# Deeper software pipeline for the attention and batch-norm kernel: finer input loads, re-lagged stages, PE warm-up, shortened statistics tail

A Trainium2 kernel in raw Bass, reviewed for correctness before it was run.

## The reference

~~~python
import numpy as np
import jax
import jax.numpy as jnp
def _softmax(x, axis=-1):
    return jax.nn.softmax(x, axis=axis)
def _gelu(x):
    return jax.nn.gelu(x, approximate=True)
def _silu(x):
    return jax.nn.silu(x)
def _sigmoid(x):
    return jax.nn.sigmoid(x)
def _layernorm(x, axis=-1, eps=1e-05):
    m = jnp.mean(x, axis=axis, keepdims=True)
    v = jnp.var(x, axis=axis, keepdims=True)
    return (x - m) / jnp.sqrt(v + eps)
def _scatter_add(tgt, idx, src, axis=0):
    return tgt.at[idx].add(src)
def _segment_sum(src, seg, n):
    return jax.ops.segment_sum(src, seg, n)
kernel_name = 'mk_conv_seq_d1_conv_nchw512_r4_563306'
def setup_inputs(seed: int=0):
    np.random.seed(seed)
    _w = jnp.asarray
    def _rec_inputs():
        import jax
        import jax.numpy as jnp
        _gk = jax.random.key(seed)
        x = -0.000125 + 0.9999 * jax.random.normal(jax.random.fold_in(_gk, 1), (16, 128, 16, 16), jnp.float32)
        return x
    x = _rec_inputs()
    def _L0_conv_setup():
        import jax, jax.numpy as jnp
        import numpy as np
        B, C, H, W, HEADS = (16, 128, 16, 16, 8)
        EPS = 1e-05
        key = jax.random.key(seed)
        ks = jax.random.split(key, 5)
        s = C ** (-0.5)
        return {'x': jax.random.normal(ks[0], (B, C, H, W), dtype=jnp.float32), 'Wq': jax.random.normal(ks[1], (C, C), dtype=jnp.float32) * s, 'Wk': jax.random.normal(ks[2], (C, C), dtype=jnp.float32) * s, 'Wv': jax.random.normal(ks[3], (C, C), dtype=jnp.float32) * s, 'Wo': jax.random.normal(ks[4], (C, C), dtype=jnp.float32) * s, 'gamma': jnp.ones((C,), dtype=jnp.float32), 'beta': jnp.zeros((C,), dtype=jnp.float32)}
    _L0_conv_all = _L0_conv_setup()
    _L0_conv_in = {k: v for k, v in _L0_conv_all.items() if k in ('Wq', 'Wk', 'Wv', 'Wo', 'gamma', 'beta')}
    del _L0_conv_all
    return {'x': x, 'L0_conv_Wq': _L0_conv_in['Wq'], 'L0_conv_Wk': _L0_conv_in['Wk'], 'L0_conv_Wv': _L0_conv_in['Wv'], 'L0_conv_Wo': _L0_conv_in['Wo'], 'L0_conv_gamma': _L0_conv_in['gamma'], 'L0_conv_beta': _L0_conv_in['beta']}
def reference(x, L0_conv_Wq, L0_conv_Wk, L0_conv_Wv, L0_conv_Wo, L0_conv_gamma, L0_conv_beta):
    import jax
    import jax.numpy as jnp
    def _L0_conv_ref(x, Wq, Wk, Wv, Wo, gamma, beta):
        import jax, jax.numpy as jnp
        import numpy as np
        B, C, H, W, HEADS = (16, 128, 16, 16, 8)
        EPS = 1e-05
        Bb, Cc, Hh, Ww = x.shape
        d = Cc // HEADS
        n = Hh * Ww
        def proj(Wt):
            return jnp.einsum('oc,bchw->bohw', Wt, x).reshape(Bb, HEADS, d, n)
        q = proj(Wq)
        k = proj(Wk)
        v = proj(Wv)
        k = jax.nn.softmax(k, axis=-2)
        context = jnp.einsum('bhdn,bhen->bhde', k, v)
        out = jnp.einsum('bhdn,bhde->bhen', q, context)
        out = out.reshape(Bb, Cc, Hh, Ww)
        out = jnp.einsum('oc,bchw->bohw', Wo, out)
        y = out + x
        mean = jnp.mean(y, axis=(0, 2, 3), keepdims=True)
        var = jnp.var(y, axis=(0, 2, 3), keepdims=True)
        yn = (y - mean) * jax.lax.rsqrt(var + EPS)
        return yn * gamma[None, :, None, None] + beta[None, :, None, None]
    def _gn(v, G=32, eps=1e-05):
        B_, C_, H_, W_ = v.shape
        g = v.reshape(B_, G, C_ // G, H_, W_)
        m = jnp.mean(g, axis=(2, 3, 4), keepdims=True)
        s = jnp.var(g, axis=(2, 3, 4), keepdims=True)
        return ((g - m) / jnp.sqrt(s + eps)).reshape(v.shape)
    def _ln_c(v, eps=1e-06):
        m = jnp.mean(v, axis=1, keepdims=True)
        s = jnp.var(v, axis=1, keepdims=True)
        return (v - m) / jnp.sqrt(s + eps)
    def _ln_t(v, eps=1e-05):
        m = jnp.mean(v, axis=-1, keepdims=True)
        s = jnp.var(v, axis=-1, keepdims=True)
        return (v - m) / jnp.sqrt(s + eps)
    def _to_tokens(v):
        B_, C_, H_, W_ = v.shape
        return v.reshape(B_, C_, H_ * W_).transpose(0, 2, 1)
    def _from_tokens(t, like):
        B_, C_, H_, W_ = like.shape
        return t.transpose(0, 2, 1).reshape(B_, C_, H_, W_)
    x = _L0_conv_ref(x, L0_conv_Wq, L0_conv_Wk, L0_conv_Wv, L0_conv_Wo, L0_conv_gamma, L0_conv_beta)
    return x
_drawn_inputs = setup_inputs
def setup_inputs(seed=0):
    import zlib
    import numpy as np
    out = dict(_drawn_inputs(seed))
    spreads = {'L0_conv_gamma': (1.0, 0.2), 'L0_conv_beta': (0.0, 0.1)}
    factors = {}
    for name, (base, spread) in spreads.items():
        noise = np.random.default_rng([zlib.crc32(name.encode()), seed]).standard_normal(out[name].shape)
        drawn = base * np.exp(spread * noise) if base else spread * noise
        out[name] = jnp.asarray(drawn.astype(out[name].dtype))
    for name, factor in factors.items():
        out[name] = (out[name] * factor).astype(out[name].dtype)
    return out
~~~

## The kernel before

This version passed the check below.

~~~python
from contextlib import ExitStack
import concourse.bass as bass
from concourse import mybir
ALU = mybir.AluOpType
ACT = mybir.ActivationFunctionType
AX = mybir.AxisListType
F32 = mybir.dt.float32
F32R = mybir.dt.float32r
BF16 = mybir.dt.bfloat16
B = 16
C = 128
N = 256
HEADS = 8
D = C // HEADS
CH = N // 128
PAIRS = B // 2
PN = 2 * N
EPS = 1e-5
def attention_batchnorm(nc: bass.Bass, x, w, affine, out):
    with ExitStack() as ctx:
        def sb(name, shape, dt=F32):
            return ctx.enter_context(nc.sbuf_tensor(name, shape, dt))
        def ps(name, shape, dt=F32):
            return ctx.enter_context(nc.psum_tensor(name, shape, dt))
        def sem(name):
            return ctx.enter_context(nc.semaphore(name))
        w_sb = sb("w_sb", [C, 4 * C])
        wkv = w_sb[:, 0:2 * C]
        wq = w_sb[:, 2 * C:3 * C]
        woT = w_sb[:, 3 * C:4 * C]
        wkv_hi = sb("wkv_hi", [C, 2 * C], F32R)
        wkv_lo = sb("wkv_lo", [C, 2 * C], F32R)
        head_mask = sb("head_mask", [C, C])
        identity = sb("identity", [C, 2, C], BF16)
        gamma_beta = sb("gamma_beta", [C, 2])
        x_sb = sb("x_sb", [C, PAIRS, PN])
        y_sb = sb("y_sb", [C, PAIRS, PN])
        x_hi = sb("x_hi", [C, PAIRS, PN], F32R)
        x_lo = sb("x_lo", [C, PAIRS, PN], F32R)
        k_max = sb("k_max", [128, PAIRS, 2 * CH * HEADS])
        probs = sb("probs", [128, PAIRS, 2 * CH, C])
        k_sum = sb("k_sum", [128, PAIRS, 2 * CH * HEADS])
        k_inv = sb("k_inv", [128, PAIRS, 2 * CH * HEADS])
        v_sb = sb("v_sb", [128, PAIRS, 2 * CH, C])
        ct_sb = sb("ct_sb", [C, PAIRS, 2, C])
        u_sb = sb("u_sb", [C, PAIRS, 2 * C])
        a_hi = sb("a_hi", [C, PAIRS, 2 * C], F32R)
        a_lo = sb("a_lo", [C, PAIRS, 2 * C], F32R)
        stats = sb("stats", [C, PAIRS * 6])
        mean_var = sb("mean_var", [C, 2])
        var_eps = sb("var_eps", [C, 1])
        std = sb("std", [C, 1])
        rstd = sb("rstd", [C, 1])
        scale = sb("scale", [C, 1])
        mean_scale = sb("mean_scale", [C, 1])
        shift = sb("shift", [C, 1])
        kv_ps = ps("kv_ps", [128, 2, 2 * CH, 2 * C])
        ct_ps = ps("ct_ps", [C, 512])
        u_ps = ps("u_ps", [C, 512])
        a_ps = ps("a_ps", [C, 512])
        y_ps = ps("y_ps", [C, PN])
        w_landed = sem("w_landed")
        affine_landed = sem("affine_landed")
        x_landed = [sem(f"x_landed{i}") for i in range(4)]
        mask_zeroed = sem("mask_zeroed")
        consts_ready = sem("consts_ready")
        w_hi_ready = sem("w_hi_ready")
        w_lo_ready = sem("w_lo_ready")
        x_hi_ready = sem("x_hi_ready")
        x_lo_ready = sem("x_lo_ready")
        kv_ready = sem("kv_ready")
        max_ready = sem("max_ready")
        shift_ready = sem("shift_ready")
        exp_ready = sem("exp_ready")
        sum_ready = sem("sum_ready")
        inv_ready = sem("inv_ready")
        probs_ready = sem("probs_ready")
        v_ready = sem("v_ready")
        ct_ready = sem("ct_ready")
        ct_masked = sem("ct_masked")
        u_ready = sem("u_ready")
        u_copied = sem("u_copied")
        a_ready = sem("a_ready")
        a_hi_ready = sem("a_hi_ready")
        a_lo_ready = sem("a_lo_ready")
        y_ready = sem("y_ready")
        y_copied = sem("y_copied")
        y_counted = sem("y_counted")
        final_step = sem("final_step")
        std_ready = sem("std_ready")
        affine_ready = sem("affine_ready")
        out_by_vector = sem("out_by_vector")
        out_by_scalar = sem("out_by_scalar")
        stored = sem("stored")
        PIECES = [(0, 1), (1, 2), (2, 4), (4, 8)]
        x_view = x_sb[:, :, :].rearrange("c p (b n) -> c (p b) n", n=N)
        y_view = y_sb[:, :, :].rearrange("c p (b n) -> c (p b) n", n=N)
        LAST_OF_VECTOR = {0: 1, 1: 2, 3: 3, 4: 4, 6: 5}
        LAST_OF_SCALAR = {2: 1, 5: 2, 7: 3}
        def run_slots(*stages):
            for t in range(-1, PAIRS + 5):
                for stage, lag in stages:
                    if 0 <= t - lag < PAIRS:
                        stage(t - lag)
        block = ctx.enter_context(nc.Block())
        @block.sync
        def _(sp):
            sp.dma_start(x_view[:, 0:2, :], x[0:2].rearrange("b c n -> c b n")).then_inc(x_landed[0], 16)
            sp.dma_start(w_sb[:, :], w).then_inc(w_landed, 16)
            for i, (lo, hi) in enumerate(PIECES[1:], 1):
                sp.dma_start(x_view[:, 2 * lo:2 * hi, :],
                             x[2 * lo:2 * hi].rearrange("b c n -> c b n")).then_inc(x_landed[i], 16)
            sp.dma_start(gamma_beta[:, :], affine).then_inc(affine_landed, 16)
            for p in range(PAIRS):
                if p in LAST_OF_VECTOR:
                    sp.wait_ge(out_by_vector, LAST_OF_VECTOR[p])
                else:
                    sp.wait_ge(out_by_scalar, LAST_OF_SCALAR[p])
                sp.dma_start(out[2 * p:2 * p + 2].rearrange("b c n -> c b n"),
                             y_view[:, 2 * p:2 * p + 2, :]).then_inc(stored, 16)
            sp.wait_ge(stored, 16 * PAIRS)
        @block.gpsimd
        def _(pool):
            nc.gpsimd.memset(head_mask[:, :], 1.0).then_inc(mask_zeroed, 1)
            nc.gpsimd.memset(identity[:, :, :], 0.0).then_inc(mask_zeroed, 1)
            pool.wait_ge(mask_zeroed, 2)
            blocks = head_mask[:, :].rearrange("p (h d) -> p h d", d=D)
            nc.gpsimd.affine_select(out=blocks, in_=blocks, compare_op=ALU.is_ge, fill=0.0, base=0,
                                    pattern=[[-D, HEADS], [0, D]], channel_multiplier=1).then_inc(mask_zeroed, 1)
            pool.wait_ge(mask_zeroed, 3)
            nc.gpsimd.affine_select(out=blocks, in_=blocks, compare_op=ALU.is_ge, fill=0.0, base=D - 1,
                                    pattern=[[D, HEADS], [0, D]], channel_multiplier=-1).then_inc(consts_ready, 1)
            nc.gpsimd.affine_select(out=identity[:, :, :], in_=identity[:, :, :], compare_op=ALU.not_equal,
                                    fill=1.0, base=0, pattern=[[0, 2], [-1, C]],
                                    channel_multiplier=1).then_inc(consts_ready, 1)
            def split_lo(p):
                pool.wait_ge(x_hi_ready, p + 1)
                nc.gpsimd.tensor_tensor(x_lo[:, p, :], x_sb[:, p, :], x_hi[:, p, :].bitcast(F32),
                                        ALU.subtract).then_inc(x_lo_ready, 1)
            def normalise(p):
                pool.wait_ge(inv_ready, p + 1)
                inv = k_inv[:, p, :].rearrange("n (g o) -> n g o", o=1).to_broadcast([128, 2 * CH * HEADS, D])
                heads = probs[:, p].rearrange("n g (h d) -> n (g h) d", d=D)
                nc.gpsimd.tensor_tensor(heads, heads, inv, ALU.mult).then_inc(probs_ready, 1)
            run_slots((normalise, 1), (split_lo, -1))
        @block.scalar
        def _(act):
            def split_hi(p):
                for i, (lo, hi) in enumerate(PIECES):
                    if p == lo:
                        act.wait_ge(x_landed[i], 16)
                nc.scalar.activation(x_hi[:, p, :], x_sb[:, p, :], ACT.Copy).then_inc(x_hi_ready, 1)
            def exponentials(p):
                act.wait_ge(shift_ready, p + 1)
                nc.scalar.activation(probs[:, p], probs[:, p], ACT.Exp).then_inc(exp_ready, 1)
            def copy_values(p):
                nc.scalar.activation(v_sb[:, p], kv_ps[:, p % 2, :, C:2 * C], ACT.Copy).then_inc(v_ready, 1)
            def copy_u(p):
                act.wait_ge(u_ready, p + 1)
                nc.scalar.activation(u_sb[:, p, :], u_ps[:, 0:2 * C], ACT.Copy).then_inc(u_copied, 1)
            def split_a_hi(p):
                act.wait_ge(a_ready, p + 1)
                nc.scalar.activation(a_hi[:, p, :], a_ps[:, 0:2 * C], ACT.Copy).then_inc(a_hi_ready, 1)
            def copy_y(p):
                act.wait_ge(y_ready, p + 1)
                nc.scalar.activation(y_sb[:, p, :], y_ps[:, :], ACT.Copy).then_inc(y_copied, 1)
            run_slots((exponentials, 1), (copy_y, 4), (copy_values, 1), (copy_u, 2), (split_hi, -1), (split_a_hi, 2))
            act.wait_ge(final_step, 2)
            nc.scalar.activation(std[:, :], var_eps[:, :], ACT.Sqrt).then_inc(std_ready, 1)
            act.wait_ge(affine_ready, 1)
            for p in LAST_OF_SCALAR:
                seg = y_sb[:, p, :]
                nc.scalar.activation(seg, seg, ACT.Identity, bias=shift[:, 0:1],
                                     scale=scale[:, 0:1]).then_inc(out_by_scalar, 1)
        @block.vector
        def _(dve):
            dve.wait_ge(w_landed, 16)
            nc.vector.tensor_copy(wkv_hi[:, :], wkv).then_inc(w_hi_ready, 1)
            dve.wait_ge(w_hi_ready, 1)
            nc.vector.tensor_tensor(wkv_lo[:, :], wkv, wkv_hi[:, :].bitcast(F32), ALU.subtract).then_inc(w_lo_ready, 1)
            def shift_keys(p):
                keys = kv_ps[:, p % 2, :, 0:C].rearrange("n g (h d) -> n g h d", d=D)
                dve.wait_ge(kv_ready, p + 1)
                nc.vector.tensor_reduce(k_max[:, p, :], keys, AX.X, ALU.max).then_inc(max_ready, 1)
                dve.wait_ge(max_ready, p + 1)
                largest = k_max[:, p, :].rearrange("n (g h o) -> n g h o", g=2 * CH, o=1)
                nc.vector.tensor_tensor(probs[:, p].rearrange("n g (h d) -> n g h d", d=D), keys,
                                        largest.to_broadcast([128, 2 * CH, HEADS, D]),
                                        ALU.subtract).then_inc(shift_ready, 1)
            def sum_heads(p):
                dve.wait_ge(exp_ready, p + 1)
                nc.vector.tensor_reduce(k_sum[:, p, :], probs[:, p].rearrange("n g (h d) -> n (g h) d", d=D),
                                        AX.X, ALU.add).then_inc(sum_ready, 1)
                dve.wait_ge(sum_ready, p + 1)
                nc.vector.reciprocal(k_inv[:, p, :], k_sum[:, p, :]).then_inc(inv_ready, 1)
            def mask_context(p):
                dve.wait_ge(ct_ready, p + 1)
                if p == 0:
                    dve.wait_ge(consts_ready, 2)
                nc.vector.tensor_tensor(ct_sb[:, p], ct_ps[:, 0:2 * C].rearrange("e (b d) -> e b d", b=2),
                                        head_mask[:, :].rearrange("e (o d) -> e o d", o=1).to_broadcast([C, 2, C]),
                                        ALU.mult).then_inc(ct_masked, 1)
            def split_a_lo(p):
                dve.wait_ge(a_hi_ready, p + 1)
                nc.vector.tensor_tensor(a_lo[:, p, :], a_ps[:, 0:2 * C], a_hi[:, p, :].bitcast(F32),
                                        ALU.subtract).then_inc(a_lo_ready, 1)
            def count_y(p):
                dve.wait_ge(y_copied, p + 1)
                nc.vector.bn_stats(stats[:, p * 6:(p + 1) * 6], y_sb[:, p, :]).then_inc(y_counted, 1)
            run_slots((sum_heads, 1), (mask_context, 2), (count_y, 4), (shift_keys, 0), (split_a_lo, 2))
            dve.wait_ge(y_counted, PAIRS)
            nc.vector.bn_aggr(mean_var[:, :], stats[:, :]).then_inc(final_step, 1)
            dve.wait_ge(final_step, 1)
            nc.vector.tensor_scalar(var_eps[:, :], mean_var[:, 1:2], EPS, None, ALU.add).then_inc(final_step, 1)
            dve.wait_ge(std_ready, 1)
            nc.vector.reciprocal(rstd[:, :], std[:, :]).then_inc(final_step, 1)
            dve.wait_ge(final_step, 3)
            dve.wait_ge(affine_landed, 16)
            nc.vector.tensor_tensor(scale[:, :], rstd[:, :], gamma_beta[:, 0:1], ALU.mult).then_inc(final_step, 1)
            dve.wait_ge(final_step, 4)
            nc.vector.tensor_tensor(mean_scale[:, :], mean_var[:, 0:1], scale[:, :], ALU.mult).then_inc(final_step, 1)
            dve.wait_ge(final_step, 5)
            nc.vector.tensor_tensor(shift[:, :], gamma_beta[:, 1:2], mean_scale[:, :],
                                    ALU.subtract).then_inc(affine_ready, 1)
            dve.wait_ge(affine_ready, 1)
            dve.wait_ge(y_copied, PAIRS)
            for p in LAST_OF_VECTOR:
                seg = y_sb[:, p, :]
                nc.vector.tensor_scalar(seg, seg, scale[:, 0:1], shift[:, 0:1], ALU.mult,
                                        ALU.add).then_inc(out_by_vector, 1)
        @block.tensor
        def _(pe):
            def project(p, image):
                if image == 0:
                    pe.wait_ge(x_hi_ready, p + 1)
                    if p >= 2:
                        pe.wait_ge(v_ready, p - 1)
                    if p == 0:
                        pe.wait_ge(w_lo_ready, 1)
                    pe.wait_ge(x_lo_ready, p + 1)
                for g in range(CH * image, CH * image + CH):
                    px = slice(g * 128, (g + 1) * 128)
                    kv = kv_ps[:, p % 2, g, :]
                    nc.tensor.matmul(kv, x_hi[:, p, px], wkv_hi[:, :], start=True, stop=False)
                    nc.tensor.matmul(kv, x_hi[:, p, px], wkv_lo[:, :], start=False, stop=False)
                    last = nc.tensor.matmul(kv, x_lo[:, p, px], wkv_hi[:, :], start=False, stop=True)
                if image == 1:
                    last.then_inc(kv_ready, 1)
            def context(p):
                pe.wait_ge(probs_ready, p + 1)
                pe.wait_ge(v_ready, p + 1)
                if p >= 1:
                    pe.wait_ge(ct_masked, p)
                for image in range(2):
                    for g in range(CH):
                        last = nc.tensor.matmul(ct_ps[:, image * C:(image + 1) * C], v_sb[:, p, image * CH + g, :],
                                                probs[:, p, image * CH + g, :], start=(g == 0), stop=(g == CH - 1))
                last.then_inc(ct_ready, 1)
            def times_wo(p):
                pe.wait_ge(ct_masked, p + 1)
                if p >= 1:
                    pe.wait_ge(u_copied, p)
                for image in range(2):
                    last = nc.tensor.matmul(u_ps[:, image * C:(image + 1) * C], ct_sb[:, p, image, :], woT,
                                            start=True, stop=True)
                last.then_inc(u_ready, 1)
            def times_wq(p):
                if p >= 1:
                    pe.wait_ge(a_lo_ready, p)
                if p == 0:
                    pe.wait_ge(consts_ready, 2)
                nc.tensor.matmul(a_ps[:, 0:2 * C], identity[:, 0, :], identity[:, :, :].rearrange("c b o -> c (b o)"),
                                 start=True, stop=False)
                pe.wait_ge(u_copied, p + 1)
                nc.tensor.matmul(a_ps[:, 0:2 * C], wq, u_sb[:, p, :], start=False, stop=True).then_inc(a_ready, 1)
            def apply(p):
                pe.wait_ge(a_hi_ready, p + 1)
                if p >= 1:
                    pe.wait_ge(y_copied, p)
                pe.wait_ge(a_lo_ready, p + 1)
                for image in range(2):
                    y = y_ps[:, image * N:(image + 1) * N]
                    cols, px = slice(image * C, (image + 1) * C), slice(image * N, (image + 1) * N)
                    nc.tensor.matmul(y, a_hi[:, p, cols], x_hi[:, p, px], start=True, stop=False)
                    nc.tensor.matmul(y, a_hi[:, p, cols], x_lo[:, p, px], start=False, stop=False)
                    last = nc.tensor.matmul(y, a_lo[:, p, cols], x_hi[:, p, px], start=False, stop=True)
                last.then_inc(y_ready, 1)
            run_slots((context, 2), (lambda p: project(p, 0), 0), (times_wo, 2), (lambda p: project(p, 1), 0),
                      (times_wq, 2), (apply, 3))
def kernel(x, L0_conv_Wq, L0_conv_Wk, L0_conv_Wv, L0_conv_Wo, L0_conv_gamma, L0_conv_beta):
    import numpy as np
    import concourse.bacc as bacc
    from concourse.bass_utils import run_bass_kernel_spmd
    x = np.asarray(x)
    shape = x.shape
    arrays = {
        "x_dram": np.ascontiguousarray(x).reshape(B, C, N),
        "w_dram": np.concatenate([np.asarray(L0_conv_Wk).T, np.asarray(L0_conv_Wv).T,
                                  np.asarray(L0_conv_Wq), np.asarray(L0_conv_Wo).T], axis=1),
        "affine_dram": np.stack([np.asarray(L0_conv_gamma), np.asarray(L0_conv_beta)], axis=1),
    }
    nc = bacc.Bacc("TRN2", target_bir_lowering=False, num_devices=1)
    args = [nc.dram_tensor(n, a.shape, mybir.dt.from_np(a.dtype), kind="ExternalInput").ap()
            for n, a in arrays.items()]
    args.append(nc.dram_tensor("out_dram", (B, C, N), F32, kind="ExternalOutput").ap())
    attention_batchnorm(nc, *args)
    result = run_bass_kernel_spmd(nc, [arrays], core_ids=[0])
    return result.results[0]["out_dram"].reshape(shape)
~~~

## The change

The change aims to start the PE sooner and keep it busy. Weights and x arrive in smaller pieces, the first pair is split into high and low parts image by image (the low part on the Vector engine), and ten dummy matmuls warm the array. Stage lags are widened so that each engine finds its inputs ready. The tail reads the last pair straight from PSUM, folds epsilon into the Sqrt bias, fuses the shift computation and issues stores in uneven pieces.

~~~diff
--- before.py
+++ after.py
@@ -45,24 +45,27 @@
         ct_sb = sb("ct_sb", [C, PAIRS, 2, C])
         u_sb = sb("u_sb", [C, PAIRS, 2 * C])
         a_hi = sb("a_hi", [C, PAIRS, 2 * C], F32R)
         a_lo = sb("a_lo", [C, PAIRS, 2 * C], F32R)
+        warm = sb("warm", [C, 512], BF16)
         stats = sb("stats", [C, PAIRS * 6])
         mean_var = sb("mean_var", [C, 2])
-        var_eps = sb("var_eps", [C, 1])
+        eps = sb("eps", [C, 1])
         std = sb("std", [C, 1])
         rstd = sb("rstd", [C, 1])
         scale = sb("scale", [C, 1])
-        mean_scale = sb("mean_scale", [C, 1])
         shift = sb("shift", [C, 1])
         kv_ps = ps("kv_ps", [128, 2, 2 * CH, 2 * C])
         ct_ps = ps("ct_ps", [C, 512])
         u_ps = ps("u_ps", [C, 512])
         a_ps = ps("a_ps", [C, 512])
         y_ps = ps("y_ps", [C, PN])
-        w_landed = sem("w_landed")
+        wkv_landed = sem("wkv_landed")
+        wqo_landed = sem("wqo_landed")
+        warm_set = sem("warm_set")
+        eps_set = sem("eps_set")
         affine_landed = sem("affine_landed")
-        x_landed = [sem(f"x_landed{i}") for i in range(4)]
+        x_landed = [sem(f"x_landed{i}") for i in range(5)]
         mask_zeroed = sem("mask_zeroed")
         consts_ready = sem("consts_ready")
         w_hi_ready = sem("w_hi_ready")
         w_lo_ready = sem("w_lo_ready")
@@ -85,41 +88,48 @@
         a_lo_ready = sem("a_lo_ready")
         y_ready = sem("y_ready")
         y_copied = sem("y_copied")
         y_counted = sem("y_counted")
-        final_step = sem("final_step")
+        aggregated = sem("aggregated")
+        rstd_ready = sem("rstd_ready")
+        scale_ready = sem("scale_ready")
+        shift_final = sem("shift_final")
         std_ready = sem("std_ready")
-        affine_ready = sem("affine_ready")
         out_by_vector = sem("out_by_vector")
         out_by_scalar = sem("out_by_scalar")
         stored = sem("stored")
-        PIECES = [(0, 1), (1, 2), (2, 4), (4, 8)]
+        PIECES = [(0, 1), (1, 2), (2, 4), (4, 8), (8, 16)]
         x_view = x_sb[:, :, :].rearrange("c p (b n) -> c (p b) n", n=N)
         y_view = y_sb[:, :, :].rearrange("c p (b n) -> c (p b) n", n=N)
-        LAST_OF_VECTOR = {0: 1, 1: 2, 3: 3, 4: 4, 6: 5}
-        LAST_OF_SCALAR = {2: 1, 5: 2, 7: 3}
+        y_all = y_sb[:, :, :].rearrange("c p n -> c (p n)")
+        BY_VECTOR = [(0, N), (N, PN), (PN, 2 * PN), (3 * PN, 4 * PN), (4 * PN, 5 * PN), (5 * PN, 6 * PN)]
+        BY_SCALAR = [2, 7, 6]
+        STORES = [(0, 1, 1, 0), (1, 4, 3, 0), (4, 6, 0, 1), (6, 8, 4, 0), (8, 12, 6, 0), (12, 16, 0, 3)]
+        LAG_C, LAG_A, LAG_Y = 3, 4, 5
+        WARM_UP = 10
+        AHEAD = 2
+        POOL_AHEAD = 2
         def run_slots(*stages):
-            for t in range(-1, PAIRS + 5):
+            for t in range(-2, PAIRS + 6):
                 for stage, lag in stages:
                     if 0 <= t - lag < PAIRS:
                         stage(t - lag)
         block = ctx.enter_context(nc.Block())
         @block.sync
         def _(sp):
-            sp.dma_start(x_view[:, 0:2, :], x[0:2].rearrange("b c n -> c b n")).then_inc(x_landed[0], 16)
-            sp.dma_start(w_sb[:, :], w).then_inc(w_landed, 16)
-            for i, (lo, hi) in enumerate(PIECES[1:], 1):
-                sp.dma_start(x_view[:, 2 * lo:2 * hi, :],
-                             x[2 * lo:2 * hi].rearrange("b c n -> c b n")).then_inc(x_landed[i], 16)
+            sp.dma_start(w_sb[:, 0:2 * C], w[:, 0:2 * C]).then_inc(wkv_landed, 16)
+            for i, (lo, hi) in enumerate(PIECES):
+                sp.dma_start(x_view[:, lo:hi, :], x[lo:hi].rearrange("b c n -> c b n")).then_inc(x_landed[i], 16)
+                if i == 2:
+                    sp.dma_start(w_sb[:, 2 * C:4 * C], w[:, 2 * C:4 * C]).then_inc(wqo_landed, 16)
             sp.dma_start(gamma_beta[:, :], affine).then_inc(affine_landed, 16)
-            for p in range(PAIRS):
-                if p in LAST_OF_VECTOR:
-                    sp.wait_ge(out_by_vector, LAST_OF_VECTOR[p])
-                else:
-                    sp.wait_ge(out_by_scalar, LAST_OF_SCALAR[p])
-                sp.dma_start(out[2 * p:2 * p + 2].rearrange("b c n -> c b n"),
-                             y_view[:, 2 * p:2 * p + 2, :]).then_inc(stored, 16)
-            sp.wait_ge(stored, 16 * PAIRS)
+            for lo, hi, vector_steps, scalar_steps in STORES:
+                if vector_steps:
+                    sp.wait_ge(out_by_vector, vector_steps)
+                if scalar_steps:
+                    sp.wait_ge(out_by_scalar, scalar_steps)
+                sp.dma_start(out[lo:hi].rearrange("b c n -> c b n"), y_view[:, lo:hi, :]).then_inc(stored, 16)
+            sp.wait_ge(stored, 16 * len(STORES))
         @block.gpsimd
         def _(pool):
             nc.gpsimd.memset(head_mask[:, :], 1.0).then_inc(mask_zeroed, 1)
             nc.gpsimd.memset(identity[:, :, :], 0.0).then_inc(mask_zeroed, 1)
@@ -133,24 +143,32 @@
             nc.gpsimd.affine_select(out=identity[:, :, :], in_=identity[:, :, :], compare_op=ALU.not_equal,
                                     fill=1.0, base=0, pattern=[[0, 2], [-1, C]],
                                     channel_multiplier=1).then_inc(consts_ready, 1)
             def split_lo(p):
-                pool.wait_ge(x_hi_ready, p + 1)
+                pool.wait_ge(x_hi_ready, 2 * p + 2)
                 nc.gpsimd.tensor_tensor(x_lo[:, p, :], x_sb[:, p, :], x_hi[:, p, :].bitcast(F32),
-                                        ALU.subtract).then_inc(x_lo_ready, 1)
+                                        ALU.subtract).then_inc(x_lo_ready, 2)
             def normalise(p):
                 pool.wait_ge(inv_ready, p + 1)
                 inv = k_inv[:, p, :].rearrange("n (g o) -> n g o", o=1).to_broadcast([128, 2 * CH * HEADS, D])
                 heads = probs[:, p].rearrange("n g (h d) -> n (g h) d", d=D)
                 nc.gpsimd.tensor_tensor(heads, heads, inv, ALU.mult).then_inc(probs_ready, 1)
-            run_slots((normalise, 1), (split_lo, -1))
+            for p in range(1, POOL_AHEAD):
+                split_lo(p)
+            run_slots((normalise, 0), (lambda p: split_lo(p) if p >= POOL_AHEAD else None, -AHEAD))
         @block.scalar
         def _(act):
             def split_hi(p):
                 for i, (lo, hi) in enumerate(PIECES):
-                    if p == lo:
+                    if lo == 2 * p:
                         act.wait_ge(x_landed[i], 16)
-                nc.scalar.activation(x_hi[:, p, :], x_sb[:, p, :], ACT.Copy).then_inc(x_hi_ready, 1)
+                nc.scalar.activation(x_hi[:, p, :], x_sb[:, p, :], ACT.Copy).then_inc(x_hi_ready, 2)
+            for image in range(2):
+                act.wait_ge(x_landed[image], 16)
+                px = slice(image * N, (image + 1) * N)
+                nc.scalar.activation(x_hi[:, 0, px], x_sb[:, 0, px], ACT.Copy).then_inc(x_hi_ready, 1)
+            for p in range(1, AHEAD):
+                split_hi(p)
             def exponentials(p):
                 act.wait_ge(shift_ready, p + 1)
                 nc.scalar.activation(probs[:, p], probs[:, p], ACT.Exp).then_inc(exp_ready, 1)
             def copy_values(p):
@@ -163,35 +181,48 @@
                 nc.scalar.activation(a_hi[:, p, :], a_ps[:, 0:2 * C], ACT.Copy).then_inc(a_hi_ready, 1)
             def copy_y(p):
                 act.wait_ge(y_ready, p + 1)
                 nc.scalar.activation(y_sb[:, p, :], y_ps[:, :], ACT.Copy).then_inc(y_copied, 1)
-            run_slots((exponentials, 1), (copy_y, 4), (copy_values, 1), (copy_u, 2), (split_hi, -1), (split_a_hi, 2))
-            act.wait_ge(final_step, 2)
-            nc.scalar.activation(std[:, :], var_eps[:, :], ACT.Sqrt).then_inc(std_ready, 1)
-            act.wait_ge(affine_ready, 1)
-            for p in LAST_OF_SCALAR:
-                seg = y_sb[:, p, :]
-                nc.scalar.activation(seg, seg, ACT.Identity, bias=shift[:, 0:1],
-                                     scale=scale[:, 0:1]).then_inc(out_by_scalar, 1)
+            def copy_y_but_last(p):
+                if p < PAIRS - 1:
+                    copy_y(p)
+            run_slots((split_a_hi, LAG_A), (copy_u, LAG_C), (exponentials, 0), (copy_y_but_last, LAG_Y), (copy_values, 0),
+                      (lambda p: split_hi(p) if p >= AHEAD else None, -AHEAD))
+            act.wait_ge(aggregated, 1)
+            nc.scalar.activation(std[:, :], mean_var[:, 1:2], ACT.Sqrt, bias=eps[:, 0:1]).then_inc(std_ready, 1)
+            act.wait_ge(shift_final, 1)
+            for p in BY_SCALAR:
+                nc.scalar.activation(y_sb[:, p, :], y_sb[:, p, :] if p < PAIRS - 1 else y_ps[:, :], ACT.Identity,
+                                     bias=shift[:, 0:1], scale=scale[:, 0:1]).then_inc(out_by_scalar, 1)
         @block.vector
         def _(dve):
-            dve.wait_ge(w_landed, 16)
+            nc.vector.memset(warm[:, :], 0.0).then_inc(warm_set, 1)
+            nc.vector.memset(eps[:, :], EPS).then_inc(eps_set, 1)
+            dve.wait_ge(wkv_landed, 16)
             nc.vector.tensor_copy(wkv_hi[:, :], wkv).then_inc(w_hi_ready, 1)
             dve.wait_ge(w_hi_ready, 1)
             nc.vector.tensor_tensor(wkv_lo[:, :], wkv, wkv_hi[:, :].bitcast(F32), ALU.subtract).then_inc(w_lo_ready, 1)
+            for image in range(2):
+                dve.wait_ge(x_hi_ready, image + 1)
+                px = slice(image * N, (image + 1) * N)
+                nc.vector.tensor_tensor(x_lo[:, 0, px], x_sb[:, 0, px], x_hi[:, 0, px].bitcast(F32),
+                                        ALU.subtract).then_inc(x_lo_ready, 1)
+            def keys(p):
+                return kv_ps[:, p % 2, :, 0:C].rearrange("n g (h d) -> n g h d", d=D)
+            def largest_keys(p):
+                dve.wait_ge(kv_ready, p + 1)
+                nc.vector.tensor_reduce(k_max[:, p, :], keys(p), AX.X, ALU.max).then_inc(max_ready, 1)
             def shift_keys(p):
-                keys = kv_ps[:, p % 2, :, 0:C].rearrange("n g (h d) -> n g h d", d=D)
-                dve.wait_ge(kv_ready, p + 1)
-                nc.vector.tensor_reduce(k_max[:, p, :], keys, AX.X, ALU.max).then_inc(max_ready, 1)
                 dve.wait_ge(max_ready, p + 1)
                 largest = k_max[:, p, :].rearrange("n (g h o) -> n g h o", g=2 * CH, o=1)
-                nc.vector.tensor_tensor(probs[:, p].rearrange("n g (h d) -> n g h d", d=D), keys,
+                nc.vector.tensor_tensor(probs[:, p].rearrange("n g (h d) -> n g h d", d=D), keys(p),
                                         largest.to_broadcast([128, 2 * CH, HEADS, D]),
                                         ALU.subtract).then_inc(shift_ready, 1)
             def sum_heads(p):
                 dve.wait_ge(exp_ready, p + 1)
                 nc.vector.tensor_reduce(k_sum[:, p, :], probs[:, p].rearrange("n g (h d) -> n (g h) d", d=D),
                                         AX.X, ALU.add).then_inc(sum_ready, 1)
+            def invert_sums(p):
                 dve.wait_ge(sum_ready, p + 1)
                 nc.vector.reciprocal(k_inv[:, p, :], k_sum[:, p, :]).then_inc(inv_ready, 1)
             def mask_context(p):
                 dve.wait_ge(ct_ready, p + 1)
@@ -204,41 +235,43 @@
                 dve.wait_ge(a_hi_ready, p + 1)
                 nc.vector.tensor_tensor(a_lo[:, p, :], a_ps[:, 0:2 * C], a_hi[:, p, :].bitcast(F32),
                                         ALU.subtract).then_inc(a_lo_ready, 1)
             def count_y(p):
-                dve.wait_ge(y_copied, p + 1)
-                nc.vector.bn_stats(stats[:, p * 6:(p + 1) * 6], y_sb[:, p, :]).then_inc(y_counted, 1)
-            run_slots((sum_heads, 1), (mask_context, 2), (count_y, 4), (shift_keys, 0), (split_a_lo, 2))
+                if p < PAIRS - 1:
+                    dve.wait_ge(y_copied, p + 1)
+                else:
+                    dve.wait_ge(y_ready, p + 1)
+                nc.vector.bn_stats(stats[:, p * 6:(p + 1) * 6], y_sb[:, p, :] if p < PAIRS - 1 else y_ps[:, :]
+                                   ).then_inc(y_counted, 1)
+            run_slots((largest_keys, 0), (mask_context, LAG_C), (shift_keys, 0), (split_a_lo, LAG_A), (count_y, LAG_Y + 1),
+                      (sum_heads, 0), (invert_sums, 0))
             dve.wait_ge(y_counted, PAIRS)
-            nc.vector.bn_aggr(mean_var[:, :], stats[:, :]).then_inc(final_step, 1)
-            dve.wait_ge(final_step, 1)
-            nc.vector.tensor_scalar(var_eps[:, :], mean_var[:, 1:2], EPS, None, ALU.add).then_inc(final_step, 1)
+            nc.vector.bn_aggr(mean_var[:, :], stats[:, :]).then_inc(aggregated, 1)
             dve.wait_ge(std_ready, 1)
-            nc.vector.reciprocal(rstd[:, :], std[:, :]).then_inc(final_step, 1)
-            dve.wait_ge(final_step, 3)
+            nc.vector.reciprocal(rstd[:, :], std[:, :]).then_inc(rstd_ready, 1)
+            dve.wait_ge(rstd_ready, 1)
             dve.wait_ge(affine_landed, 16)
-            nc.vector.tensor_tensor(scale[:, :], rstd[:, :], gamma_beta[:, 0:1], ALU.mult).then_inc(final_step, 1)
-            dve.wait_ge(final_step, 4)
-            nc.vector.tensor_tensor(mean_scale[:, :], mean_var[:, 0:1], scale[:, :], ALU.mult).then_inc(final_step, 1)
-            dve.wait_ge(final_step, 5)
-            nc.vector.tensor_tensor(shift[:, :], gamma_beta[:, 1:2], mean_scale[:, :],
-                                    ALU.subtract).then_inc(affine_ready, 1)
-            dve.wait_ge(affine_ready, 1)
-            dve.wait_ge(y_copied, PAIRS)
-            for p in LAST_OF_VECTOR:
-                seg = y_sb[:, p, :]
+            nc.vector.tensor_tensor(scale[:, :], rstd[:, :], gamma_beta[:, 0:1], ALU.mult).then_inc(scale_ready, 1)
+            dve.wait_ge(scale_ready, 1)
+            nc.vector.scalar_tensor_tensor(out=shift[:, :], in0=mean_var[:, 0:1], scalar=scale[:, 0:1],
+                                           in1=gamma_beta[:, 1:2], op0=ALU.mult, op1=ALU.subtract,
+                                           reverse1=True).then_inc(shift_final, 1)
+            dve.wait_ge(shift_final, 1)
+            dve.wait_ge(y_copied, PAIRS - 1)
+            for lo, hi in BY_VECTOR:
+                seg = y_all[:, lo:hi]
                 nc.vector.tensor_scalar(seg, seg, scale[:, 0:1], shift[:, 0:1], ALU.mult,
                                         ALU.add).then_inc(out_by_vector, 1)
         @block.tensor
         def _(pe):
             def project(p, image):
+                pe.wait_ge(x_hi_ready, 2 * p + image + 1)
                 if image == 0:
-                    pe.wait_ge(x_hi_ready, p + 1)
                     if p >= 2:
                         pe.wait_ge(v_ready, p - 1)
                     if p == 0:
                         pe.wait_ge(w_lo_ready, 1)
-                    pe.wait_ge(x_lo_ready, p + 1)
+                pe.wait_ge(x_lo_ready, 2 * p + image + 1)
                 for g in range(CH * image, CH * image + CH):
                     px = slice(g * 128, (g + 1) * 128)
                     kv = kv_ps[:, p % 2, g, :]
                     nc.tensor.matmul(kv, x_hi[:, p, px], wkv_hi[:, :], start=True, stop=False)
@@ -256,8 +289,10 @@
                         last = nc.tensor.matmul(ct_ps[:, image * C:(image + 1) * C], v_sb[:, p, image * CH + g, :],
                                                 probs[:, p, image * CH + g, :], start=(g == 0), stop=(g == CH - 1))
                 last.then_inc(ct_ready, 1)
             def times_wo(p):
+                if p == 0:
+                    pe.wait_ge(wqo_landed, 16)
                 pe.wait_ge(ct_masked, p + 1)
                 if p >= 1:
                     pe.wait_ge(u_copied, p)
                 for image in range(2):
@@ -284,10 +319,13 @@
                     nc.tensor.matmul(y, a_hi[:, p, cols], x_hi[:, p, px], start=True, stop=False)
                     nc.tensor.matmul(y, a_hi[:, p, cols], x_lo[:, p, px], start=False, stop=False)
                     last = nc.tensor.matmul(y, a_lo[:, p, cols], x_hi[:, p, px], start=False, stop=True)
                 last.then_inc(y_ready, 1)
-            run_slots((context, 2), (lambda p: project(p, 0), 0), (times_wo, 2), (lambda p: project(p, 1), 0),
-                      (times_wq, 2), (apply, 3))
+            pe.wait_ge(warm_set, 1)
+            for _ in range(WARM_UP):
+                nc.tensor.matmul(y_ps[:, :], warm[:, 0:C], warm[:, :], start=True, stop=True)
+            run_slots((lambda p: project(p, 0), 0), (lambda p: project(p, 1), 0), (context, LAG_C), (times_wq, LAG_A),
+                      (times_wo, LAG_C), (apply, LAG_Y))
 def kernel(x, L0_conv_Wq, L0_conv_Wk, L0_conv_Wv, L0_conv_Wo, L0_conv_gamma, L0_conv_beta):
     import numpy as np
     import concourse.bacc as bacc
     from concourse.bass_utils import run_bass_kernel_spmd
~~~

## The check

The check is the build for the chip, then a run in the instruction-level simulator with its race detector on. The run must end, and the outputs must be finite and agree with the reference within bounds. The ways it can end:

A. it passes
B. a data race: two accesses to the same memory (SBUF, PSUM or DRAM) that nothing orders, a PSUM bank conflict among them
C. a semaphore race: a wait that different increments can meet, or an increment or clear that is not ordered with a wait and can change what the wait sees
D. deadlock or hang: instructions wait on each other for ever, whether the build finds the cycle, the simulator stops, or the run times out
E. NaN or inf turns up in an output or on the way
F. wrong values: finite, but they differ from the reference by more than the check allows
G. a read of memory that was never written or still holds another tile's data, or an access out of bounds
H. the build refuses the kernel: no space, an operand or instruction that the hardware rules do not allow, or a check of the builder such as low-precision accumulation
I. the chip stops the program with an error

## The review, before the run

**Split of x, the riskiest area.** `x_hi_ready` is raised only by ACT: +1, +1 for the two images of pair 0, then +2 per pair, 16 in all. Waits of `2 * p + image + 1` and `2 * p + 2` match that.

`x_lo_ready` now has two producers. Vector raises it by 1 for each image of pair 0, and Pool raises it by 2 in `split_lo(p)` for pairs 1 to 7. PE waits `x_lo_ready >= 2 * p + image + 1`, so 1 and 2 for pair 0.

Pool runs `split_lo(1)` before its slots, behind only `pool.wait_ge(x_hi_ready, 4)`. That needs ACT's two image copies and `split_hi(1)`, which wait only on `x_landed[0..2]`. Vector's work on pair 0 waits on `wkv_landed`, two weight operations and `x_hi_ready`. No wait orders Vector's two increments before Pool's +2.

Pool's +2 alone can therefore meet PE's waits for 1 and 2. PE also waits for `w_lo_ready`, but Vector raises that before it writes `x_lo[:, 0]`, so it does not help. PE could then read pair 0 of `x_lo` unwritten.

The likely timing hides this. Pool needs the third x piece, a 512-column ACT copy and its own 512-column subtract, while Vector needs two 256-column subtracts. The values should come out right, but a detector that asks which increments can meet a wait should object. Previously Pool alone raised this semaphore.

`split_lo(2)` is not part of the problem. It follows `normalise(0)`, which depends on the first `kv_ready`.

**Slots.** `range(-2, 14)` covers lag -2 to lag 6, and `count_y(7)` falls at t=13. In slot t PE runs project(t), context(t-3), times_wq(t-4), times_wo(t-3), apply(t-5).
- times_wo(t-3) needs mask_context(t-3), which Vector runs after largest_keys(t); both feeding matmuls precede it on PE.
- copy_u(t-3) precedes exponentials(t) on ACT, and Vector masks before shift_keys(t), so no cycle forms.
- Inputs for project(t) come from slot t-2. No deadlock found.

**PSUM.** All eight banks are used: four for `kv_ps` and one for each other tensor.
- `kv_ps[p % 2]` is rewritten after `v_ready >= p - 1`. That follows both key reads, through `shift_ready` and the exponentials.
- `ct_ps`, `u_ps` and `a_ps` keep their waits.
- Warm-up writes to `y_ps` precede apply(0) on the same engine and nobody reads them.
- For pair 7, Vector reads `y_ps` after `y_ready >= 8`. ACT reads it only after `aggregated` and `shift_final`, so the two reads do not overlap.

**Weights.** `wqo_landed` is awaited in times_wo(0), slot 3; times_wq(0) is in slot 4. Vector touches only the `wkv` half.

**Tail.** `BY_VECTOR` covers pairs 0, 1, 3, 4, 5 and `BY_SCALAR` covers 2, 7, 6. Each `STORES` entry waits for exactly its pieces, and 6 × 16 equals the final wait. `y_copied` reaches 7, as awaited. With the operand order reversed, shift is beta − mean·scale.

**`eps`.** Nothing waits on `eps_set`. ACT reads `eps` after `aggregated`, raised by a later Vector instruction. The Trainium skill's TensorE page calls VectorE strict FIFO, so completion order should cover it. This is a lesser doubt.

**Build.** Compute increments of 2 are new here, and the Trainium skill's overview says compute semaphores step by 1. The `reverse1` argument is also new. Either might be refused, though neither looks likely. SBUF use is about 137 KiB per partition. Operand dtypes repeat patterns the earlier kernel already used.

**Numerics.** The arithmetic is unchanged apart from epsilon entering through the bias.

Least trusted: `x_lo_ready` shared by Vector's pair-0 split and Pool's `split_lo(1)`.

A 21%, B 9%, C 60%, D 1%, E 1%, F 1%, G 1%, H 5%, I 1%.

Forecast: C

## The result

The version failed with a semaphore race.

~~~text
SemaphoreRace: Pool (I-85) increments semaphore 115:x_lo_ready from 2 to 4 and is not ordered after PE (I-364)'s wait for it >= 1, which can be met by DVE (I-215) (incremented it to 1) and also by this update: on hardware the wait may pass after either.
~~~

## The repair

A later version passed the same check. Against the failing version:

~~~diff
--- before.py
+++ after.py
@@ -71,6 +71,7 @@
         w_lo_ready = sem("w_lo_ready")
         x_hi_ready = sem("x_hi_ready")
         x_lo_ready = sem("x_lo_ready")
+        first_lo_ready = sem("first_lo_ready")
         kv_ready = sem("kv_ready")
         max_ready = sem("max_ready")
         shift_ready = sem("shift_ready")
@@ -146,7 +147,7 @@
             def split_lo(p):
                 pool.wait_ge(x_hi_ready, 2 * p + 2)
                 nc.gpsimd.tensor_tensor(x_lo[:, p, :], x_sb[:, p, :], x_hi[:, p, :].bitcast(F32),
-                                        ALU.subtract).then_inc(x_lo_ready, 2)
+                                        ALU.subtract).then_inc(x_lo_ready, 1)
             def normalise(p):
                 pool.wait_ge(inv_ready, p + 1)
                 inv = k_inv[:, p, :].rearrange("n (g o) -> n g o", o=1).to_broadcast([128, 2 * CH * HEADS, D])
@@ -205,7 +206,7 @@
                 dve.wait_ge(x_hi_ready, image + 1)
                 px = slice(image * N, (image + 1) * N)
                 nc.vector.tensor_tensor(x_lo[:, 0, px], x_sb[:, 0, px], x_hi[:, 0, px].bitcast(F32),
-                                        ALU.subtract).then_inc(x_lo_ready, 1)
+                                        ALU.subtract).then_inc(first_lo_ready, 1)
             def keys(p):
                 return kv_ps[:, p % 2, :, 0:C].rearrange("n g (h d) -> n g h d", d=D)
             def largest_keys(p):
@@ -270,7 +271,10 @@
                         pe.wait_ge(v_ready, p - 1)
                     if p == 0:
                         pe.wait_ge(w_lo_ready, 1)
-                pe.wait_ge(x_lo_ready, 2 * p + image + 1)
+                if p == 0:
+                    pe.wait_ge(first_lo_ready, image + 1)
+                elif image == 0:
+                    pe.wait_ge(x_lo_ready, p)
                 for g in range(CH * image, CH * image + CH):
                     px = slice(g * 128, (g + 1) * 128)
                     kv = kv_ps[:, p % 2, g, :]
~~~

## Which parts matter

Each of these was run through the same check:

- only the part of the repair at lines 74 to 74 (from `kv_ready = sem("kv_ready")`) of the failing version: failed with a semaphore race, as before
- only the part of the repair at lines 149 to 149 (from `ALU.subtract).then_inc(x_lo_ready, 2)`) of the failing version: failed with a semaphore race, as before
- the repair without its part at lines 149 to 149 (from `ALU.subtract).then_inc(x_lo_ready, 2)`) of the failing version: read memory that it had not written, or went out of bounds ("RuntimeError: Attempt to read data for sbuf tensor x_lo (id: 15) accessed memory that's uninitialized")
- the repair without its part at lines 208 to 208 (from `ALU.subtract).then_inc(x_lo_ready, 1)`) of the failing version: deadlocked ("DeadlockException: Deadlock detected! / simulate(): machine quiescent with 43 timeline(s) still parked — deadlock: /   core 0 I-101: parked on DeviceAcquire { device: Engine { engine: Pool, component: WAIT_STAGE }, role: OTHER, parts: DeviceParts { mask: 65535, mode: 0 } }")
- the repair without its part at lines 273 to 273 (from `pe.wait_ge(x_lo_ready, 2 * p + image + 1)`) of the failing version: failed with a data race ("RaceCondition: Single-core race (core 0) / READ(x_lo) without proper synchronization with prior op WRITE(x_lo) which is DVE instruction #5, but this READ is only synchronized with DVE instructions through #4. / Prior Instruction I-215 : DVE TensorTensor wait:S[x_hi_ready]>=1 out=[dt.float32r@x_lo_set:[[4096, 128], [1, 256]]] in=[dt.float32@x_sb_set:[[4096, 128], [1, 256]], dt.float32@x_hi_set:[[4096, 128], [1, 256]]] op=AluOpType.subtract  update:S[first_lo_ready]++1")

## Why

**The fault.** In the failing version two engines raise `x_lo_ready`, and nothing orders Vector's increments before Pool's first one. Vector raises it by 1 for each image of pair 0. Pool raises it by 2 in `split_lo(p)` for pairs 1 to 7. PE waits on the running total: `pe.wait_ge(x_lo_ready, 2 * p + image + 1)`, so for 1 and 2 in pair 0.

A total that either engine's increments can reach says nothing about who contributed. Pool's first split is `split_lo(1)`, issued before its slots by `for p in range(1, POOL_AHEAD):`. Its only wait is `pool.wait_ge(x_hi_ready, 2 * p + 2)`, that is 4. ACT alone reaches 4 with two image copies and `split_hi(1)`, and these wait only on `x_landed`. Neither Vector's pair-0 subtracts nor PE's wait lies upstream of Pool's +2.

**The message.** In the simulated order Vector went to 1 and 2, then Pool went "from 2 to 4". Two increments from Vector plus Pool's first +2 make that step, so it is `split_lo(1)`. The detector objects because the same update, had it come first, would also meet PE's wait for 1. The later Pool splits are different: `split_lo(2)` follows `normalise(0)`, which depends on the first `kv_ready`, hence on both pair-0 waits having passed.

`pe.wait_ge(w_lo_ready, 1)` does not close the gap. Vector raises `w_lo_ready` before it starts on `x_lo[:, 0]`.

**The repair.** Vector's two increments move to a new semaphore, `first_lo_ready`. PE waits on it with `image + 1` for pair 0, so only Vector can meet those waits. `x_lo_ready` is left to Pool, which adds 1 per pair from pair 1 on, and PE waits for `p` once per pair. Each semaphore then has one producer whose increments come in code order. This is a cure: the wait now means that the bytes are written.

**What the runs decide.**
- The new semaphore's declaration alone, or the change of +2 to +1 alone, leaves the same race.
- Without the change at line 273, PE keeps the old wait on `x_lo_ready`, which only Pool now raises. The result is a data race on `x_lo` against Vector's I-215. This shows that a wait met by Pool's increment does not order PE's read after Vector's write.
- Without the change at line 208, nothing raises `first_lo_ready`. PE's wait for it in `project(0, 0)`, right after the warm-up matmuls, never passes, and the engines that need its results stop too.
- Without the change at line 149, Pool's first +2 already meets the wait of 2 for pair 2, and by this arithmetic PE can run before `split_lo(2)`. The run reported an uninitialised read of `x_lo`.

So lines 208 and 273, with the declaration, separate the producers. Line 149 only makes Pool's count fit the new wait `p`. Keeping +2 and waiting for `2 * p` should serve as well (not run).

The repair leaves the rest of the change alone. The lags, the warm-up, the stores, `reverse1`, the unawaited `eps_set` and the +2 steps on `x_hi_ready` all stay in the version that passes.

**Not settled.** The failing run stopped at the detector, so no output values were seen. The uninitialised-read message names the tensor, not the pair.

## On a chip

It could do harm: if the weight load lands late, Pool can raise the semaphore first, and PE can read pair 0 of `x_lo` before Vector has finished writing it, which can spoil the keys and values of those images. This rests on the code and on the Trainium skill's architecture overview, which says engines run in parallel and synchronise only through semaphores. How often the order would occur on a chip is not shown; in the simulated run Pool's increment came last.

## The review in hindsight

The review named the cause and chose the right letter. The deciding step was to list every engine that raises `x_lo_ready`, and then what must happen before each increment: "No wait orders Vector's two increments before Pool's +2." From there "Pool's +2 alone can therefore meet PE's waits for 1 and 2" follows, and the tool's message names exactly the wait for 1.

It also closed the two tempting ways out. It noted that `w_lo_ready` is raised before `x_lo[:, 0]` is written, and that `split_lo(2)` is ordered through `normalise(0)`. It kept likely timing apart from guaranteed order, which fits a run where Pool did come last.

The lesser doubts did not matter to the check: increments of 2 (on `x_hi_ready`), `reverse1` and the unawaited `eps_set` all remain in the version that passed.

## What to carry to other kernels

When part of a producer's work moves to a second engine, check every semaphore the two now share. For each wait, ask whether any mix of the increments can reach its value before every write it stands for is done. Where nothing orders the two producers' increments, give each its own semaphore, and change increments and waits together: here, leaving out one changed increment or the changed wait gave a data race, a deadlock or an uninitialised read.
